# Two graph-attention layers on 4096 nodes with residual sums and row normalisation

A Trainium2 kernel in raw Bass, and a series of changes to it. Each change is traced through the code, then its result is given.

The kernel makes five sweeps over 32 tiles of 128 nodes: sweeps 0 and 1 for the first layer, sweeps 2 to 4 for the second. Sync streams adjacency tiles into a four-slot ring, act and dve score, exponentiate, mask or scale them, and pe accumulates 129-column blocks, the last column being the denominator, three to a bank in six PSUM banks. Dve computes reciprocal factors, then dve and act read the banks out, while pool adds residuals, takes the -0.5 powers and normalises the first layer's rows. The dictionaries `plan0`, `plan1` and `plan2` place the per-group stages between tiles, and counting semaphores order every engine, `Chain` doing so for steps on one engine. Finished groups pass through the four-slot buffer `fin` to `out`, and a guarded branch recomputes all rows when any node is counted as far.

## The inputs

The reference program's inputs, by name, type and shape:

~~~text
x: float32 [4096, 128]
adj: float32 [4096, 4096]
L0_gnn_weight: float32 [128, 128]
L0_gnn_a_l: float32 [128]
L0_gnn_a_r: float32 [128]
L0_gnn_b: float32 [128]
L1_gnn_w: float32 [128, 128]
L1_gnn_w_a: float32 [128, 2]
L1_gnn_a: float32 [4, 1]
~~~

## The kernel

This version passes the check below. Parts that the changes do not touch are left out, as marked.

~~~python
from contextlib import ExitStack
import numpy as np
import concourse.bass as bass
from concourse import mybir
ALU = mybir.AluOpType
ACT = mybir.ActivationFunctionType
F32 = mybir.dt.float32
F16 = mybir.dt.float16
BF16 = mybir.dt.bfloat16
I8 = mybir.dt.int8
I32 = mybir.dt.int32
AX = mybir.AxisListType
P = 128
N = 4096
D = 128
DA = D + 1
DV = D + 2
TILES = N // P
HALF = N // 2
HB = HALF // P
QB = HB // 2
RING = 4
STEP = 2 * RING
TURNS = TILES // RING
AHEAD = 2
BANK = 512
PER_BANK = BANK // DA
BANKS = -(-HB // PER_BANK)
SLOTS = BANKS * PER_BANK
H_GROUPS = -(-TILES // 3)
START = H_GROUPS + 1
GROUP = 4
GROUPS = TILES // GROUP
FIN = 4
A_GROUPS = GROUPS // 2
ACT_SLOT = 2
RESIDENT = TILES // 2
SWEEPS0 = 2
L1 = 2
SLOPE = 0.2
EPS = 1e-5
TINY = 1e-12
LOG2E = 1.4426950408889634
LN2_HI = 355.0 / 512.0
LN2_LO = -2.12194440e-4
EXPONENT = 1 << 23
EXP_MASK = 0x7F800000
V_SCALE = 13
W_WIDTHS = [D + 2, D, D, D, D, P, 2, P, 1]
W_AT = [sum(W_WIDTHS[:k]) for k in range(len(W_WIDTHS) + 1)]
W_COLS = W_AT[-1]
NEG_INF = -1e18
WARM_UP = 12
TE_LOW, TE_HIGH = 47.0, 187.0
class Chain:
    def __init__(self, eng, sem, call, per):
        self.eng, self.sem, self.call, self.per, self.k = eng, sem, call, per, 0
    def inc(self, ins):
        self.k += 1
        ins.then_inc(self.sem, 1)
    def wait(self):
        self.eng.wait_ge(self.sem, self.call * self.per + self.k)
    def step(self, ins):
        self.inc(ins)
        self.wait()
    def end(self):
        assert self.k == self.per, (self.k, self.per)
class Tile:
    def __init__(self, w, base, i=0, step=0):
        self.w, self.base = w, base
        self.fixed = step == 0
        self.jt = base + i * step
        self.n = w * TILES + self.jt
        self.slot = base % RING
        self.turn = w * TURNS + base // RING + i * (step // RING)
        self.resident = base % 2 == 1
        self.half = base // 2 + i * (step // 2)
        self.again_slot = base // 2 % RING
        self.again_turn = base // STEP + i * (step // STEP)
        self.first = self.fixed and base == 0
        self.last = self.fixed and base == TILES - 1
        self.at = (i, step)
    def ahead(self, k):
        if self.fixed and self.base + k >= TILES:
            return Tile(self.w + 1, self.base + k - TILES)
        return Tile(self.w, self.base + k, *self.at)
def turns(eng, w, lo, hi, tile, step=RING, before=None):
    with eng.Fori(0, (hi - lo) // step) as i:
        for u in range(step):
            if before and u % RING == 0:
                before(i * (step // RING) + u // RING)
            tile(Tile(w, lo + u, i, step))
def build(nc, adjT, adj, xT, x, weights_d, out):
    with ExitStack() as ctx:
        def sb(name, shape, dt=F32):
            return ctx.enter_context(nc.sbuf_tensor(name, shape, dt))
        def sem(name):
            return ctx.enter_context(nc.semaphore(name))
# ... lines 99 to 102 left out
        V = sb("V", [P, TILES * 2 * DV], F16)
# ... lines 104 to 124 left out
        den = sb("den", [P, SLOTS])
        coef = sb("coef", [P, SLOTS])
        none = sb("none", [P, SLOTS])
        stats = sb("stats", [P, GROUP, 6])
        scratch = sb("scratch", [P, 2])
        mv = [sb(f"mv{k}", [P, GROUP, 2]) for k in range(2)]
        veps = [sb(f"veps{k}", [P, GROUP]) for k in range(2)]
        rstd = [sb(f"rstd{k}", [P, GROUP]) for k in range(2)]
        shift = [sb(f"shift{k}", [P, GROUP]) for k in range(2)]
        t_stats = sb("t_stats", [P, QB, 6])
        t_mv = sb("t_mv", [P, QB, 2])
        t_veps = sb("t_veps", [P, QB])
        t_rstd = sb("t_rstd", [P, QB])
        t_half_neg = sb("t_half_neg", [P, QB])
        half_neg = t_half_neg[:, 0:GROUP]
        x1n = sb("x1n", [P, GROUP, D])
        x1T = sb("x1T", [P, GROUP * P])
        xsum = sb("xsum", [P, GROUPS])
        xtot = sb("xtot", [P, 1])
        hmean = sb("hmean", [P, D])
        k_int = sb("k_int", [P, GROUP], I32)
        u1 = sb("u1", [P, GROUP])
        u2 = sb("u2", [P, GROUP])
        rj = sb("rj", [P, GROUP])
# ... lines 149 to 176 left out
        acc = ctx.enter_context(nc.psum_tensor("acc", [P, BANKS, BANK], F32))
        ps_t = ctx.enter_context(nc.psum_tensor("ps_t", [P, BANK], F32))
        ps_h = ctx.enter_context(nc.psum_tensor("ps_h", [P, BANK], F32))
        small = [ps_t, ps_h]
        def el_bank(c):
            return acc[:, c % BANKS, :]
        def acc_of(block, bank0=0):
            c = block % PER_BANK * DA
            return acc[:, bank0 + block // PER_BANK, c:c + DA]
        def den_of(bank0, lo, hi):
            return acc[:, bank0 + lo:bank0 + hi, 0:PER_BANK * DA].rearrange(
                "p k (s c) -> p k s c", c=DA)[:, :, :, D]
        def by_bank(t, lo, hi):
            return t[:, lo * PER_BANK:hi * PER_BANK].rearrange("p (k s) -> p k s", s=PER_BANK)
        w_in = sem("w_in")
# ... lines 192 to 209 left out
        masked = sem("masked")
        scaled_v = sem("scaled_v")
        scaled_a = sem("scaled_a")
        tile_used = sem("tile_used")
        first_done = sem("first_done")
        coef_done = sem("coef_done")
        freed_v = sem("freed_v")
        freed_a = sem("freed_a")
        y0_added = sem("y0_added")
        own = {k: sem(f"own_{k}") for k in ("y", "var", "pow", "parts", "mask", "coef", "stats", "tail", "mean", "k", "far")}
        var_done = sem("var_done")
        rstd_done = sem("rstd_done")
        norm_done = sem("norm_done")
        x1_kept = sem("x1_kept")
        t_done = sem("t_done")
        t_copied = sem("t_copied")
        h_done = sem("h_done")
        u_done = sem("u_done")
        r_done = sem("r_done")
# ... lines 229 to 263 left out
        g_acc = sem("g_acc")
        g_var = sem("g_var")
        g_pow = sem("g_pow")
        g_row = sem("g_row")
        g_stored = sem("g_stored")
        BLOCKS = [HB, HB, HB, QB, QB]
        COL0 = [0, HALF, 0, HALF, HALF + QB * P]
        BANK0 = [0, 0, 0, 0, BANKS // 2]
        NBANKS = [-(-n // PER_BANK) for n in BLOCKS]
        FIRST = [BANKS // 2, BANKS // 2, BANKS // 2, 1, NBANKS[-1]]
        DVE_BANKS = [[0, 1, 2], [0, 1, 2], [0, 2, 4], [0], range(NBANKS[-1])]
        ACT_BANKS = [[k for k in range(n) if k not in d] for n, d in zip(NBANKS, DVE_BANKS)]
        SHARE = len(DVE_BANKS[0]) * PER_BANK
        def read_before(banks, w, bank=None):
            return sum(len(banks[v]) for v in range(w)) + (banks[w].index(bank) + 1 if bank is not None else 0)
        def blocks_of(w, bank):
            return range(bank * PER_BANK, min((bank + 1) * PER_BANK, BLOCKS[w]))
        def obuf_row(w, n):
            return n + (QB if w == L1 + 2 else 0)
        def tiles_used(eng, t):
            if t.w or t.base >= RING:
                eng.wait_ge(tile_used, t.n - RING + 1)
        def slot_free1(eng, t):
            if t.w == L1 and t.base < RING:
                eng.wait_ge(masked, t.n - RING + 1)
            else:
                eng.wait_ge(tile_used, t.n - RING + 1)
        def adj_arrived(eng, t):
            eng.wait_ge(adj_in[t.slot], 16 * (t.turn + 1))
        def scores_by_act(t):
            return t.slot == ACT_SLOT
        def cols_of(w):
            return slice(COL0[w], COL0[w] + BLOCKS[w] * P)
        plan0 = {e: {} for e in ("pe", "act", "dve")}
        plan1 = {e: {} for e in ("pe", "act", "dve")}
        def at(plan, tile, stage, g):
            plan.setdefault(tile, []).append((stage, g))
        for k in range(A_GROUPS):
            b0 = 1 + 6 * k
            at(plan0["dve"], b0 + 1, "variance", k)
            at(plan0["pe"], b0 + 2, "turn", k)
            at(plan0["act"], b0 + 5, "copy_T", k)
            at(plan0["pe"], b0 + 4, "project", k)
            at(plan0["dve"], b0 + 6, "powers", k)
            at(plan0["act"], b0 + 8, "exp_r", k)
            at(plan0["dve"], b0 + 8, "parts", k)
            at(plan0["act"], b0 + 10, "high", k)
            at(plan0["dve"], b0 + 10, "low", k)
            b1, g = 6 * k, A_GROUPS + k
            at(plan1["dve"], b1, "variance", g)
            at(plan1["pe"], b1 + 3, "turn", g)
            at(plan1["act"], b1 + 6, "copy_T", g)
            at(plan1["pe"], b1 + 5, "project", g)
            at(plan1["dve"], b1 + 8, "powers", g)
            at(plan1["act"], b1 + 9, "exp_r", g)
            at(plan1["dve"], b1 + 10, "parts", g)
            at(plan1["act"], b1 + 10, "high", g)
            at(plan1["dve"], b1 + 11, "low", g)
        plan2 = {e: {} for e in ("act", "dve")}
        for k in range(3):
            b2 = 6 + 8 * k
            at(plan2["dve"], b2, "last_y", k)
            at(plan2["dve"], b2 + 2, "last_var", k)
            at(plan2["dve"], b2 + 4, "last_shift", k)
            at(plan2["act"], b2 + 7, "finish", k)
        for p in (plan0["dve"], plan1["dve"], plan2["dve"]):
            for tile in p:
                p[tile].sort(key=lambda s: s[1])
        def rows_out(g):
            return (out.rearrange("(t p) d -> p t d", p=P)[:, g * GROUP:(g + 1) * GROUP, :],
                    fin[:, g % FIN * GROUP:(g % FIN + 1) * GROUP, :])
        def last_rows(g):
            if g < HB // GROUP:
                return obuf[:, g * GROUP:(g + 1) * GROUP, :], g * GROUP
            g -= HB // GROUP
            return obuf[:, g * GROUP:(g + 1) * GROUP, :], g % (QB // GROUP) * GROUP
        block = ctx.enter_context(nc.Block())
        @block.sync
        def _(sp):
            def load_xT(c):
                sp.dma_start(xT_sb[:, c * 1024:(c + 1) * 1024],
                             xT[:, c * 1024:(c + 1) * 1024]).then_inc(xT_in[c], 16)
            def load(t):
                tiles_used(sp, t)
                sp.dma_start(adj_ring[:, t.slot, :],
                             adjT[t.w, bass.ds(t.jt, 1), :, :].rearrange("a p n -> p (a n)"))\
                  .then_inc(adj_in[t.slot], 16)
            sp.dma_start(weights[:, :], weights_d).then_inc(w_in, 16)
            load_xT(0)
            load_xT(1)
# ... lines 354 to 356 left out
            for jt in range(1, RING):
                load(Tile(0, jt))
            sp.dma_start(xs[:, :, :], x.rearrange("(t p) d -> p t d", p=P)).then_inc(x_in, 16)
            turns(sp, 0, RING, TILES, load)
            turns(sp, 1, 0, TILES, load)
            def load_again(t):
                if t.w == L1 and t.base < STEP:
                    sp.wait_ge(tile_used, L1 * TILES - RING + t.again_slot + 1)
                else:
                    sp.wait_ge(scaled_v, (t.w - L1) * RESIDENT + t.half - RING + 1)
                off = COL0[t.w] % HALF
                cols = BLOCKS[t.w] * P
# ... lines 369 to 371 left out
            def even(t):
                if not t.resident:
                    load_again(t)
            for jt in range(STEP):
                even(Tile(L1, jt))
            turns(sp, L1, STEP, TILES, even, STEP)
            turns(sp, L1 + 1, 0, TILES, even, STEP)
            turns(sp, L1 + 2, 0, TILES, even, STEP)
            sp.wait_ge(last_done, 1)
            sp.dma_start(*rows_out(GROUPS - 2)).then_inc(stored[(GROUPS - 2) % FIN], 16)
            for s in range(FIN):
                sp.wait_ge(stored[s], 16 * (GROUPS // FIN))
            sp.wait_ge(flag_done, 2)
            far_nodes = sp.value_load(flag[0:1, 0:1], min_val=0, max_val=N)
            with sp.If(far_nodes > 0):
                with sp.Fori(0, TILES) as t:
                    sp.wait_ge(g_e, t * 3 + 2)
                    sp.dma_start(adj_row, adj.rearrange("(t p) n -> t p n", p=P)[bass.ds(t, 1), :, :]
                                 .rearrange("a p n -> p (a n)")).then_inc(g_adj, 16)
                    sp.wait_ge(g_row, t + 1)
                    sp.dma_start(out.rearrange("(t p) d -> t p d", p=P)[bass.ds(t, 1), :, :]
                                 .rearrange("a p d -> p (a d)"), g_out[:, :]).then_inc(g_stored, 16)
        @block.gpsimd
        def _(pool):
            pool.memset(ones[:, :], 1.0).then_inc(consts, 1)
            pool.memset(zeros[:, :], 0.0).then_inc(consts, 1)
            pool.memset(fe[:, :, :], 1.0).then_inc(consts, 1)
            pool.memset(t_half_neg[:, :], -0.5).then_inc(consts, 1)
            pool.wait_ge(x_in, 16)
            pool.wait_ge(w_in, 16)
            pool.tensor_tensor(xs[:, :, :], xs[:, :, :],
                               bb.unsqueeze(1).to_broadcast([P, TILES, D]), ALU.add).then_inc(xb_done, 1)
            pool.wait_ge(consts, 4)
            pool.wait_ge(xb_done, 1)
            def add_share(w):
                pool.wait_ge(freed_a, read_before(ACT_BANKS, w + 1))
                ys = xs[:, w * HB + SHARE:(w + 1) * HB, :]
                pool.tensor_tensor(ys, ys, read0[:, 0:HB - SHARE, :], ALU.add).then_inc(y0_added, 1)
            def rsqrt(c, k=0):
                c.step(pool.tensor_tensor(rstd[k][:, :], veps[k][:, :], half_neg[:, :], ALU.pow))
            def keep(g):
                pool.wait_ge(norm_done, g + 1)
                pool.tensor_copy(xs[:, g * GROUP:(g + 1) * GROUP, :], x1n[:, :, :]).then_inc(x1_kept, 1)
            for g in range(GROUPS):
                pool.wait_ge(var_done, g + 1)
# ... lines 417 to 420 left out
                for k in range(GROUP):
                    ins = pool.tensor_scalar(x1n[:, k, :], xs[:, g * GROUP + k, :], mv[0][:, k, 0:1],
                                             rstd[0][:, k:k + 1], ALU.subtract, ALU.mult)
                ins.then_inc(norm_done, 1)
                if g % A_GROUPS == 0:
                    add_share(g // A_GROUPS)
                keep(g)
            def add_x1(g):
                w = L1 + (g >= HB // GROUP)
                pool.wait_ge(freed_v, read_before(DVE_BANKS, w + 1))
                pool.wait_ge(freed_a, read_before(ACT_BANKS, w + 1))
                rows = last_rows(g)[0]
                pool.tensor_tensor(rows, rows, xs[:, g * GROUP:(g + 1) * GROUP, :], ALU.add)\
                    .then_inc(x1_added, 1)
            def last_rsqrt(g):
                pool.wait_ge(y_done, g + 1)
                rsqrt(Chain(pool, rstd_done, GROUPS + g, 1), g % 2)
            add_x1(0)
            for g in range(4):
                if g < 3:
                    add_x1(g + 1)
                last_rsqrt(g)
            add_x1(4)
            add_x1(5)
            for g in range(4, GROUPS - 2):
                last_rsqrt(g)
            pool.wait_ge(y_done, GROUPS - 1)
            c = Chain(pool, rstd_done, 2 * GROUPS - 2, 1)
            c.step(pool.tensor_tensor(t_rstd[:, :], t_veps[:, :], t_half_neg[:, :], ALU.pow))
            pool.wait_ge(flag_done, 2)
            far_nodes = pool.value_load(flag[0:1, 0:1], min_val=0, max_val=N)
            with pool.If(far_nodes > 0):
                with pool.Fori(0, TILES) as t:
                    pool.wait_ge(g_var, t + 1)
                    pool.tensor_tensor(rstd[0][:, :], veps[0][:, :], half_neg[:, :], ALU.pow).then_inc(g_pow, 1)
        @block.scalar
        def _(act):
            def copy_el(c):
                act.wait_ge(el_done, c + 1)
                act.activation(elb[c // 4][:, c % 4 * BANK:(c % 4 + 1) * BANK], el_bank(c), ACT.Copy)\
                   .then_inc(el_copied, 1)
            def exp_F(a):
                t0 = 3 * a
                n = min(3, TILES - t0)
                act.wait_ge(elr_copied, a + 1)
                act.activation(Fj[:, t0:t0 + n], elr[:, t0:t0 + n, 1], ACT.Exp, scale=SLOPE).then_inc(F_done, 1)
            def tile0(t):
                s = t.slot
                if scores_by_act(t):
                    if t.w or t.base >= RING:
                        act.wait_ge(masked, t.n - RING + 1)
                    act.activation(pair[:, s, :], elb[t.w], ACT.Relu, bias=elr[:, bass.ds(t.jt, 1), 1])\
                       .then_inc(scored_a, 1)
                    act.wait_ge(scored_a, t.turn + 1)
                else:
                    act.wait_ge(scored_v, t.turn * (RING - 1) + s - (s > ACT_SLOT) + 1)
                ins = act.activation(pair[:, s, :], pair[:, s, :], ACT.Exp, scale=1.0 - SLOPE)
                if t.resident:
# ... lines 479 to 482 left out
            def read_out(w, parts=(0, 1)):
                if w == 1:
                    act.wait_ge(y0_added, 1)
                if w > L1:
                    act.wait_ge(norm_done, GROUPS + (2 if w == L1 + 1 else 4))
                for bank in ACT_BANKS[w]:
                    if (bank >= FIRST[w]) not in parts:
                        continue
                    act.wait_ge(coef_done, 2 * w + 1 + (bank >= FIRST[w]))
                    for n in blocks_of(w, bank):
                        dst = read0[:, n - SHARE, :] if w < L1 else obuf[:, obuf_row(w, n), :]
                        ins = act.activation(dst, acc_of(n, BANK0[w])[:, 0:D],
                                             ACT.Relu if w >= L1 else ACT.Copy, scale=coef[:, n:n + 1])
                    ins.then_inc(freed_a, 1)
            def copy_T(g):
                act.wait_ge(t_done, g + 1)
                if g:
                    act.wait_ge(h_done, g)
                act.activation(x1T[:, :], ps_t[:, :], ACT.Identity,
                               accum_out=xsum[:, g:g + 1]).then_inc(t_copied, 1)
            def exp_r(g):
                act.wait_ge(u_done, g + 1)
                act.activation(rj[:, :], u2[:, :], ACT.Exp).then_inc(r_done, 1)
            def high(g):
                act.wait_ge(q_done, g + 1)
                for k in range(GROUP):
                    ins = act.activation(V_v[:, g * GROUP + k, 0:D], ps_h[:, k * P:(k + 1) * P],
                                         ACT.Copy, scale=q[:, k:k + 1])
                ins.then_inc(hi_done, 1)
            stages = {"copy_T": copy_T, "exp_r": exp_r, "high": high}
            def scale(t):
                if not t.resident:
                    return
                slot_free1(act, t)
                act.activation(pair16[:, t.slot, 0:BLOCKS[t.w] * P],
                               signs[:, bass.ds(t.half, 1), cols_of(t.w)].rearrange("p a n -> p (a n)"),
                               ACT.Relu, scale=pj_f[:, bass.ds(t.jt, 1)]).then_inc(scaled_a, 1)
# ... lines 520 to 544 left out
            for jt in range(TILES):
                if jt == 3:
                    read_out(1)
                for stage, g in plan1["act"].get(jt, []):
                    stages[stage](g)
                if jt >= HB and jt % GROUP == 0:
                    act.wait_ge(p_done, (jt - HB) // GROUP + 2)
                scale(Tile(L1, jt))
            def finish(g):
                last = g == GROUPS - 1
                to, by = (shift[0], t_rstd[:, GROUP:QB]) if last else (shift[g % 2], rstd[g % 2])
                rows = last_rows(g)[0]
                act.wait_ge(shift_done, g + 1 - last)
                if g >= FIN:
                    act.wait_ge(stored[g % FIN], 16 * (g // FIN))
                for n in range(GROUP):
                    ins = act.activation(fin[:, g % FIN * GROUP + n, :], rows[:, n, :], ACT.Identity,
                                         bias=to[:, n:n + 1], scale=by[:, n:n + 1])
                ins.then_inc(norm_done, 1)
                act.wait_ge(norm_done, GROUPS + g + 1 - last)
                act.dma_start(*rows_out(g)).then_inc(stored[g % FIN], 16)
            for w in (L1 + 1, L1 + 2):
                scale(Tile(w, 1))
                if w == L1 + 1:
                    read_out(w - 1, (0,))
                scale(Tile(w, 3))
                read_out(w - 1, (1,) if w == L1 + 1 else (0, 1))
                for jt in range(RING, TILES):
                    for stage, k in plan2["act"].get(jt, []):
                        finish(k + (w - L1 - 1) * 3)
                    scale(Tile(w, jt))
            act.wait_ge(norm_done, GROUPS + 4)
            act.wait_ge(coef_done, 2 * (L1 + 2) + 1)
            for n in range(QB):
                act.activation(obuf[:, QB + n, :], hmean[:, :], ACT.Copy, scale=none[:, n:n + 1])\
                   .then_inc(means_done, 1)
            finish(GROUPS - 1)
            act.wait_ge(flag_done, 2)
            far_nodes = act.value_load(flag[0:1, 0:1], min_val=0, max_val=N)
            with act.If(far_nodes > 0):
                with act.Fori(0, GROUPS) as g:
                    act.wait_ge(g_t, g + 1)
                    act.activation(x1T[:, :], ps_t[:, :], ACT.Copy).then_inc(g_tc, 1)
                    act.wait_ge(g_f, g + 1)
                    act.activation(fb[:, bass.ds(g * BANK, BANK)], acc[:, 0, :], ACT.Copy).then_inc(g_fc, 1)
                    act.wait_ge(g_h, g + 1)
                    act.activation(hfull[:, bass.ds(g * GROUP, GROUP), :],
                                   acc[:, 1, :].rearrange("p (k d) -> p k d", d=D), ACT.Copy).then_inc(g_hc, 1)
                with act.Fori(0, TILES) as t:
                    act.wait_ge(g_e, t * 3 + 5)
# ... lines 595 to 601 left out
        def _(dve):
# ... lines 603 to 605 left out
            dve.wait_ge(wa_copied, 2)
            dve.wait_ge(consts, 3)
            dve.tensor_scalar(walb[:, :], ones[:, :], w0[:, D:D + 1], None, ALU.mult).then_inc(wa_copied, 1)
            dve.wait_ge(wa_done, 2)
            dve.tensor_copy(wf[:, :], ps_t[:, 16:17]).then_inc(wa_copied, 1)
            def copy_elr(a):
                t0 = 3 * a
                n = min(3, TILES - t0)
                ps = small[a % 2][:, 0:n * (D + 2)].rearrange("p (t c) -> p t c", c=D + 2)
                dve.wait_ge(h0_done, a + 1)
                dve.tensor_copy(elr[:, t0:t0 + n, :], ps[:, :, D:D + 2]).then_inc(elr_copied, 1)
            def weigh_h(a):
                t0 = 3 * a
                n = min(3, TILES - t0)
                ps = small[a % 2][:, 0:n * (D + 2)].rearrange("p (t c) -> p t c", c=D + 2)
                dve.wait_ge(F_done, a + 1)
                dve.tensor_tensor(haug[:, t0:t0 + n, 0:D], ps[:, :, 0:D],
                                  Fj[:, t0:t0 + n].unsqueeze(2).to_broadcast([P, n, D]), ALU.mult)
                dve.tensor_copy(haug[:, t0:t0 + n, D], Fj[:, t0:t0 + n]).then_inc(haug_done, 1)
            def score(t):
                if scores_by_act(t) or t.w == L1:
                    return
                if t.w or t.base >= RING:
                    dve.wait_ge(masked, t.n - RING + 1)
                dve.tensor_scalar(pair[:, t.slot, :], elb[t.w], elr[:, bass.ds(t.jt, 1), 1], 0.0,
                                  ALU.add, ALU.max).then_inc(scored_v, 1)
            def mask(t):
                s = t.slot
                dve.wait_ge(exped, t.n + 1)
                adj_arrived(dve, t)
                dve.scalar_tensor_tensor(out=adj_ring[:, s, :], in0=adj_ring[:, s, :], scalar=0.0,
                                         in1=pair[:, s, :], op0=ALU.not_equal, op1=ALU.mult)\
                   .then_inc(masked, 1)
            def tile0(t):
                score(t.ahead(AHEAD))
                mask(t)
            def factors(w, part):
                lo, hi = (0, FIRST[w]) if part == 0 else (FIRST[w], NBANKS[w])
                c = Chain(dve, own["coef"], 2 * w + part, 3)
                d, fac = by_bank(den, lo, hi), by_bank(coef, lo, hi)
                dens = den_of(BANK0[w], lo, hi)
                if part == 0:
                    if hi < NBANKS[w]:
                        dve.wait_ge(first_done, w + 1)
                    else:
                        dve.wait_ge(tile_used, TILES * (w + 1))
                    if w:
                        dve.wait_ge(freed_a, read_before(ACT_BANKS, w))
                else:
                    dve.wait_ge(tile_used, TILES * (w + 1))
                if w < L1:
                    f = by_bank(fe[:, w, :], lo, hi)
                    c.step(dve.tensor_tensor(d, dens, f, ALU.mult))
                    c.step(dve.tensor_scalar(d, d, TINY, None, ALU.max))
                    c.step(dve.reciprocal(d, d))
                    dve.tensor_tensor(fac, d, f, ALU.mult).then_inc(coef_done, 1)
                else:
                    empty = by_bank(none, lo, hi)
                    c.step(dve.tensor_scalar(empty, dens, 0.0, None, ALU.is_equal))
                    c.step(dve.tensor_tensor(d, dens, empty, ALU.add))
                    c.step(dve.reciprocal(fac, d))
                    dve.memset(scratch[:, 0:1], 0.0).then_inc(coef_done, 1)
                c.end()
            def read_out(w, between=None):
                def read(banks, part):
                    dve.wait_ge(coef_done, 2 * w + 1 + part)
                    for bank in banks:
                        for n in blocks_of(w, bank):
                            rows, factor = acc_of(n, BANK0[w])[:, 0:D], coef[:, n:n + 1]
                            if w < L1:
                                y = xs[:, w * HB + n, :]
                                ins = dve.scalar_tensor_tensor(out=y, in0=rows, scalar=factor, in1=y,
                                                               op0=ALU.mult, op1=ALU.add)
                            else:
                                ins = dve.tensor_scalar(obuf[:, obuf_row(w, n), :], rows, factor, 0.0,
                                                        ALU.mult, ALU.max)
                        ins.then_inc(freed_v, 1)
                early = 2 if w <= L1 else 1
                factors(w, 0)
                if w > L1:
                    dve.wait_ge(norm_done, GROUPS + (2 if w == L1 + 1 else 4))
                read(DVE_BANKS[w][:early], 0)
                if between:
                    between()
                factors(w, 1)
                read(DVE_BANKS[w][early:], 1)
            def moments(c, rows, k=0):
                dve.memset(scratch[:, 0:1], 0.0)
                for n in range(GROUP):
                    ins = dve.bn_stats(stats[:, n, :], rows(n))
                c.step(ins)
                dve.memset(scratch[:, 1:2], 0.0)
                for n in range(GROUP):
                    ins = dve.bn_aggr(mv[k][:, n, :], stats[:, n, :])
                c.step(ins)
# ... lines 701 to 731 left out
            def parts(g):
                c = Chain(dve, own["parts"], g, 2)
                rows = V_v[:, g * GROUP:(g + 1) * GROUP, :]
                dve.wait_ge(r_done, g + 1)
                dve.tensor_tensor(q[:, :], rj[:, :], hinv[:, :].bitcast(F32), ALU.mult).then_inc(q_done, 1)
                dve.wait_ge(q_done, g + 1)
                c.step(dve.tensor_copy(rows[:, :, D], q[:, :]))
                c.step(dve.tensor_tensor(rows[:, :, DV + D], q[:, :], rows[:, :, D], ALU.subtract))
                c.end()
            def low(g):
                dve.wait_ge(hi_done, g + 1)
                for k in range(GROUP):
                    row = V_v[:, g * GROUP + k, :]
                    ins = dve.scalar_tensor_tensor(out=row[:, DV:DV + D], in0=ps_h[:, k * P:(k + 1) * P],
                                                   scalar=q[:, k:k + 1], in1=row[:, 0:D],
                                                   op0=ALU.mult, op1=ALU.subtract)
                ins.then_inc(v_done, 1)
# ... lines 749 to 777 left out
            dve.wait_ge(elr_copied, H_GROUPS)
            turns(dve, 0, START, TILES - RING, tile0, STEP)
            for jt in range(TILES - RING, TILES):
                if jt == TILES - AHEAD:
                    dve.wait_ge(el_copied, N // BANK)
                tile0(Tile(0, jt))
            dve.wait_ge(fe_done, 2)
            dve.wait_ge(xb_done, 1)
            for jt in range(TILES):
                if jt == 1:
                    read_out(0)
                for stage, g in plan0["dve"].get(jt, []):
                    stages[stage](g)
                if jt == 26:
                    dve.wait_ge(u_done, A_GROUPS)
                    dve.tensor_reduce(kpart[:, :], kf[:, 0:HB], AX.X, ALU.max).then_inc(k_part, 1)
                if jt == 30:
                    dve.wait_ge(k_row, 1)
                    dve.tensor_reduce(k1[:, :], ps_t[0:1, 0:P], AX.X, ALU.max).then_inc(k_one, 1)
                tile0(Tile(1, jt))
            c = Chain(dve, own["k"], 0, 1)
# ... lines 799 to 801 left out
            dve.wait_ge(p_done, 1)
            def scale(t):
                if t.resident:
                    return
                slot_free1(dve, t)
                s, cols = t.again_slot, BLOCKS[t.w] * P
                dve.wait_ge(again_in[s], 16 * ((t.w - L1) * (TILES // STEP) + t.again_turn + 1))
                dve.tensor_scalar(pair16[:, t.slot, 0:cols], adj_ring[:, s, 0:cols], 0.0,
                                  pj_f[:, bass.ds(t.jt, 1)], ALU.is_gt, ALU.mult).then_inc(scaled_v, 1)
            scale(Tile(L1, 0))
            scale(Tile(L1, 2))
            read_out(1)
            for jt in range(TILES):
                for stage, g in plan1["dve"].get(jt, []):
                    stages[stage](g)
                if jt >= RING:
                    if jt >= HB and jt % GROUP == 0:
                        dve.wait_ge(p_done, (jt - HB) // GROUP + 2)
                if jt == 28:
                    dve.wait_ge(t_copied, GROUPS)
                    dve.tensor_reduce(xtot[:, :], xsum[:, :], AX.X, ALU.add).then_inc(mean_in, 1)
                    dve.wait_ge(mean_in, 1)
                    dve.tensor_scalar(xmb[:, :], ones[:, :], xtot[:, 0:1], 1.0 / N, ALU.mult, ALU.mult)\
# ... lines 825 to 828 left out
            dve.wait_ge(mean_mm, 1)
            dve.tensor_scalar(hmean[:, :], ps_t[:, 0:P], 0.0, None, ALU.max).then_inc(mean_done, 1)
            dve.wait_ge(mean_done, 1)
            c = Chain(dve, own["far"], 0, 3)
            dve.tensor_scalar(far[:, 0, :], te[:, :], TE_HIGH, None, ALU.is_gt)
            c.step(dve.tensor_scalar(far[:, 1, :], te[:, :], TE_LOW, None, ALU.is_lt))
            c.step(dve.tensor_reduce(far_any[:, :], far[:, :, :], AX.XY, ALU.add))
            dve.sem_inc(far_done, 1)
            def row_of(v, n):
                return v[:, bass.ds(n, 1), :].rearrange("p a d -> p (a d)")
            def last_y(g):
                rows, n0 = last_rows(g)
                c = Chain(dve, own["stats"], g, 1)
                dve.wait_ge(x1_added, g + 1)
                for n in range(GROUP):
                    ins = dve.scalar_tensor_tensor(out=rows[:, n, :], in0=hmean[:, :],
                                                   scalar=none[:, n0 + n:n0 + n + 1],
                                                   in1=rows[:, n, :], op0=ALU.mult, op1=ALU.add)
                c.step(ins)
                dve.memset(scratch[:, 0:1], 0.0)
                for n in range(GROUP):
                    ins = dve.bn_stats(stats[:, n, :], rows[:, n, :])
                ins.then_inc(stats_done, 1)
                c.end()
            def last_var(g):
                c = Chain(dve, own["mean"], g, 1)
                k = g % 2
                dve.wait_ge(stats_done, g + 1)
                if g >= 2:
                    dve.wait_ge(norm_done, GROUPS + g - 1)
                dve.memset(scratch[:, 1:2], 0.0)
                for n in range(GROUP):
                    ins = dve.bn_aggr(mv[k][:, n, :], stats[:, n, :])
                c.step(ins)
                dve.tensor_scalar(veps[k][:, :], mv[k][:, :, 1], EPS, None, ALU.add).then_inc(y_done, 1)
                c.end()
            def last_shift(g):
                k = g % 2
                dve.wait_ge(rstd_done, GROUPS + g + 1)
                dve.scalar_tensor_tensor(out=shift[k][:, :], in0=mv[k][:, :, 0], scalar=-1.0, in1=rstd[k][:, :],
                                         op0=ALU.mult, op1=ALU.mult).then_inc(shift_done, 1)
            stages = {"last_y": last_y, "last_var": last_var, "last_shift": last_shift}
            for w in (L1 + 1, L1 + 2):
                scale(Tile(w, 0))
                read_out(w - 1, lambda: scale(Tile(w, 2)))
                for jt in range(RING, TILES):
                    for stage, k in plan2["dve"].get(jt, []):
                        stages[stage](k + (w - L1 - 1) * 3)
                    scale(Tile(w, jt))
                if w == L1 + 2:
                    dve.wait_ge(far_sum, 1)
                    dve.tensor_copy(flag[:, :], ps_t[0:1, 256:257]).then_inc(flag_done, 1)
            c = Chain(dve, own["tail"], 0, 4)
            factors(L1 + 2, 0)
            rows = obuf[:, QB:HB, :]
            dve.wait_ge(coef_done, 2 * (L1 + 2) + 1)
            for n in range(QB):
                dve.wait_ge(means_done, n + 1)
                ins = dve.scalar_tensor_tensor(out=rows[:, n, :], in0=acc_of(n, BANK0[-1])[:, 0:D],
                                               scalar=coef[:, n:n + 1], in1=rows[:, n, :],
                                               op0=ALU.mult, op1=ALU.max)
            c.step(ins)
            c.step(dve.tensor_tensor(rows, rows, xs[:, TILES - QB:TILES, :], ALU.add))
            dve.memset(scratch[:, 0:1], 0.0)
            for n in range(QB):
                ins = dve.bn_stats(t_stats[:, n, :], rows[:, n, :])
            c.step(ins)
            dve.memset(scratch[:, 1:2], 0.0)
            for n in range(QB):
                ins = dve.bn_aggr(t_mv[:, n, :], t_stats[:, n, :])
            c.step(ins)
            dve.tensor_scalar(t_veps[:, :], t_mv[:, :, 1], EPS, None, ALU.add).then_inc(y_done, 1)
            c.end()
            dve.wait_ge(rstd_done, 2 * GROUPS - 1)
            dve.scalar_tensor_tensor(out=shift[0][:, :], in0=t_mv[:, GROUP:QB, 0], scalar=-1.0,
                                     in1=t_rstd[:, GROUP:QB], op0=ALU.mult, op1=ALU.mult).then_inc(shift_done, 1)
            dve.wait_ge(stored[(GROUPS - 2) % FIN], 16)
            for n in range(GROUP):
                ins = dve.tensor_scalar(fin[:, (GROUPS - 2) % FIN * GROUP + n, :], rows[:, n, :],
                                        t_mv[:, n, 0:1], t_rstd[:, n:n + 1], ALU.subtract, ALU.mult)
            ins.then_inc(last_done, 1)
            dve.wait_ge(flag_done, 1)
            for s in range(FIN):
                dve.wait_ge(stored[s], 16 * (GROUPS // FIN))
            dve.sem_inc(flag_done, 1)
            far_nodes = dve.value_load(flag[0:1, 0:1], min_val=0, max_val=N)
            with dve.If(far_nodes > 0):
                dve.tensor_scalar(wfb[:, :], ones[:, :], wf[:, 0:1], None, ALU.mult).then_inc(g_w, 1)
                dve.tensor_copy(x1n[:, :, :], xs[:, 0:GROUP, :]).then_inc(g_x, 1)
                with dve.Fori(0, GROUPS - 1) as g:
                    dve.wait_ge(g_hc, g + 1)
                    dve.tensor_copy(x1n[:, :, :], xs[:, bass.ds(g * GROUP + GROUP, GROUP), :]).then_inc(g_x, 1)
                dve.wait_ge(g_hc, GROUPS)
                dve.memset(scratch[:, :], 0.0).then_inc(g_e, 1)
                dve.wait_ge(g_e, 1)
                dve.memset(scratch[:, :], 0.0).then_inc(g_e, 1)
                dve.sem_inc(g_stored, 16)
                with dve.Fori(0, TILES) as t:
# ... lines 927 to 930 left out
                    c.step(dve.tensor_scalar(t_row, adj_row, 0.0, NEG_INF, ALU.is_le, ALU.mult))
                    dve.tensor_tensor(e_row, e_row, t_row, ALU.add).then_inc(g_e, 1)
                    dve.wait_ge(g_e, t * 3 + 3)
                    dve.tensor_reduce(g_max[:, :], e_row, AX.X, ALU.max, negate=True).then_inc(g_e, 1)
                    dve.wait_ge(g_e, t * 3 + 4)
                    dve.memset(scratch[:, 0:1], 0.0).then_inc(g_e, 1)
                    dve.wait_ge(g_exp, t + 1)
                    dve.wait_ge(g_acc, t + 1)
# ... lines 939 to 962 left out
            def el_rows(c):
                if c >= BANKS:
                    pe.wait_ge(el_copied, c - BANKS + 1)
                pe.matmul(el_bank(c), walb[:, :], xT_sb[:, c * BANK:(c + 1) * BANK],
                          start=True, stop=True).then_inc(el_done, 1)
# ... lines 968 to 990 left out
            def clear(bank):
                pe.matmul(acc[:, bank, 0:PER_BANK * DA], zeros[:, 0:P], zeros[:, :], start=True, stop=False,
                          skip_group_check=True)
            def bank_ready(w, bank):
                if w == 0:
                    pe.wait_ge(el_copied, N // BANK)
                else:
                    last = min(w, SWEEPS0 + 1) - 1
                    sem_, banks = (freed_v, DVE_BANKS) if bank in DVE_BANKS[last] else (freed_a, ACT_BANKS)
                    pe.wait_ge(sem_, read_before(banks, last, bank))
# ... lines 1001 to 1012 left out
            def turn(g):
                pe.wait_ge(norm_done, g + 1)
                if g:
                    pe.wait_ge(u_done, g)
                if g == A_GROUPS:
                    pe.wait_ge(p_done, 1)
                for k in range(GROUP):
                    ins = pe.transpose(ps_t[:, k * P:(k + 1) * P], x1n[:, k, :], ident)
                ins.then_inc(t_done, 1)
# ... lines 1022 to 1120 left out
def kernel(x, adj, L0_gnn_weight, L0_gnn_a_l, L0_gnn_a_r, L0_gnn_b, L1_gnn_w, L1_gnn_w_a, L1_gnn_a):
# ... lines 1122 to 1138 left out
    args = [nc.dram_tensor(k, v.shape, mybir.dt.from_np(v.dtype), kind="ExternalInput").ap()
            for k, v in arrays.items()]
    out = nc.dram_tensor("rows_out", (N, D), F32, kind="ExternalOutput").ap()
# ... lines 1142 to 1145 left out
~~~

## The check

Each version is built for the chip and then run in the instruction-level simulator with its race detector on. The run must end, and the outputs must be finite and agree with the reference within bounds. A version can fail by a data race (a PSUM bank conflict among them), a semaphore race, a deadlock, NaN or inf, wrong values, a read of memory that it has not written, or a refusal by the build. The simulator fills memory that was never written with NaN and refuses most reads of bytes that still belong to an earlier tile.

## Change 1, to the kernel above

~~~diff
--- before.py
+++ after.py
@@ -216,7 +216,8 @@
         freed_v = sem("freed_v")
         freed_a = sem("freed_a")
         y0_added = sem("y0_added")
-        own = {k: sem(f"own_{k}") for k in ("y", "var", "pow", "parts", "mask", "coef", "stats", "tail", "mean", "k", "far")}
+        own = {k: sem(f"own_{k}")
+               for k in ("var", "pow", "parts", "mask", "coef", "stats", "tail", "mean", "k", "far")}
         var_done = sem("var_done")
         rstd_done = sem("rstd_done")
         norm_done = sem("norm_done")
@@ -378,7 +379,7 @@
             turns(sp, L1 + 1, 0, TILES, even, STEP)
             turns(sp, L1 + 2, 0, TILES, even, STEP)
             sp.wait_ge(last_done, 1)
-            sp.dma_start(*rows_out(GROUPS - 2)).then_inc(stored[(GROUPS - 2) % FIN], 16)
+            sp.dma_start(*rows_out(GROUPS - 1)).then_inc(stored[(GROUPS - 1) % FIN], 16)
             for s in range(FIN):
                 sp.wait_ge(stored[s], 16 * (GROUPS // FIN))
             sp.wait_ge(flag_done, 2)
~~~

The change drops the `own["y"]` semaphore and makes sync's store after `last_done` send `rows_out(GROUPS - 1)` instead of `rows_out(GROUPS - 2)`. Two things are to be checked: whether each group's rows leave `fin` exactly once, after the slot sent has been written, and whether every `stored[s]` reaches `16 * (GROUPS // FIN)`.

`finish` handles groups 0 to 5 and 7: act writes `fin` slot `g % FIN`, waits for `norm_done`, and stores that slot. Group 6 is normalised by dve's tail into slot 2, and the last of those four instructions raises `last_done`. Sync's store directly after `sp.wait_ge(last_done, 1)` now takes `rows_out(7)`, whose source is slot 3, rows 12 to 15 of `fin`.

Slot 3 is written by act's four Identity activations in `finish(GROUPS - 1)`. They start once dve has raised `shift_done` to 7, which happens before dve's own slot 2 writes, so act and dve then run side by side. Act's writes raise `norm_done`; `last_done` is dve's and says nothing about these writes. The DMA can read slot 3 while act is still writing it, a data race on `fin`.

The second place is broken too. Group 7 is sent twice and group 6 never, so `stored[3]` heads for 48 while `stored[2]` stays at 16 against 32. That wait stands after sync's store, so the race is met first.

Verdict: it fails with a data race.

Result: the version failed with a data race.

~~~text
RaceCondition: Single-core race (core 0)
READ(haug) without proper synchronization with prior op WRITE(haug) which is Activation instruction #294, but this READ is only synchronized with Activation instructions through #293. The current op is SDMA packets on HWDGE queue of SP (qSPDynamicHW) engines 0,1,2,3,4,5,6,7,8,9,10,11,12,13,14,15 (#118 on engine 0).
Prior Instruction I-1144 : ACT Activation wait:S[stored3]>=16 out=[dt.float32@haug_set+3612:[[4128, 128], [1, 128]]] in=[dt.float32@haug_set+1548:[[4128, 128], [1, 128]], dt.float32@shift0_set:[[4, 128], [1, 1]], dt.float32@t_rstd_set+4:[[8, 128], [1, 1]], 0] func=ActivationFunctionType.Identity 
[cut]
~~~

## Change 2, to the kernel above

~~~diff
--- before.py
+++ after.py
@@ -216,7 +216,8 @@
         freed_v = sem("freed_v")
         freed_a = sem("freed_a")
         y0_added = sem("y0_added")
-        own = {k: sem(f"own_{k}") for k in ("y", "var", "pow", "parts", "mask", "coef", "stats", "tail", "mean", "k", "far")}
+        own = {k: sem(f"own_{k}")
+               for k in ("var", "pow", "parts", "mask", "coef", "stats", "tail", "mean", "k", "far")}
         var_done = sem("var_done")
         rstd_done = sem("rstd_done")
         norm_done = sem("norm_done")
@@ -270,8 +271,8 @@
         COL0 = [0, HALF, 0, HALF, HALF + QB * P]
         BANK0 = [0, 0, 0, 0, BANKS // 2]
         NBANKS = [-(-n // PER_BANK) for n in BLOCKS]
-        FIRST = [BANKS // 2, BANKS // 2, BANKS // 2, 1, NBANKS[-1]]
-        DVE_BANKS = [[0, 1, 2], [0, 1, 2], [0, 2, 4], [0], range(NBANKS[-1])]
+        FIRST = [BANKS // 2, BANKS // 2, BANKS // 2, 1, 1]
+        DVE_BANKS = [[0, 1, 2], [0, 1, 2], [0, 2, 4], [0], [0]]
         ACT_BANKS = [[k for k in range(n) if k not in d] for n, d in zip(NBANKS, DVE_BANKS)]
         SHARE = len(DVE_BANKS[0]) * PER_BANK
         def read_before(banks, w, bank=None):
@@ -321,7 +322,7 @@
             at(plan1["dve"], b1 + 11, "low", g)
         plan2 = {e: {} for e in ("act", "dve")}
         for k in range(3):
-            b2 = 6 + 8 * k
+            b2 = 8 + 7 * k
             at(plan2["dve"], b2, "last_y", k)
             at(plan2["dve"], b2 + 2, "last_var", k)
             at(plan2["dve"], b2 + 4, "last_shift", k)
~~~

The change splits the last sweep's banks in `FIRST` and `DVE_BANKS`, drops `own["y"]` and re-spaces the `plan2` stages. Two things are to be checked: whether `factors(L1 + 2, 0)` fills `coef` and `none` for all `QB` blocks that the tail uses, and whether every `acc` bank the tail reads has finished accumulating under the waits that precede the read.

`FIRST[L1 + 2]` becomes 1 while `NBANKS[-1]` is 3, so `factors(L1 + 2, 0)` has `lo, hi` equal to 0 and 1. `by_bank` then covers columns 0 to 2 of `coef` and `none`, yet the tail uses n = 0 to 7. Columns 3 to 7 still hold what `factors(L1 + 1, 1)` put into columns 3 to 8, so five blocks would take the wrong factors.

`BANK0[-1]` is 3, so blocks 0 to 2 lie in `acc` bank 3 and blocks 3 to 5 in bank 4. With `hi < NBANKS[w]`, part 0 waits for `first_done` at 5 in place of `tile_used` at 160. `factors` keeps the `tile_used` wait for part 1, the banks from `FIRST` on, and the tail calls only part 0. At n = 3 dve holds `coef_done` and `means_done`, raised by dve and act, and reads bank 4 while pe may still accumulate there.

The Trainium skill's PSUM page calls a TensorE write beside a VectorE access in one bank and quadrant a collision, whatever the bytes. It strikes at that read; the stale factors would show only when outputs are compared.

Verdict: it fails with a data race.

Result: the version failed with a data race.

~~~text
PsumBankConflict: PSUM bank conflict (core 0): DVE READ(acc) and the earlier PE WRITE(acc) both use PSUM bank 4, partitions 0-31, and nothing orders them: the earlier instruction is PE instruction #3247 and engine DVE is only synchronized with PE instructions through #3241. Two engines may not access one 2048-byte PSUM bank within the same 32-partition quadrant at the same time, reads included and whether or not their bytes overlap (here partitions 0-127 on PE and 0-127 on DVE): the bank is one single-ported RAM per partition and the hardware does not arbitrate. On trn2 the NEFF runs to completion and NRT reports TRAINIUM_NC_ERROR_TYPE_PSUM_COLLISION (NRT_EXEC_COMPLETED_WITH_ERR, code 1004), a colliding read can return corrupted data and a colliding Activation or DVE write is mostly dropped; measured for every pairing of a PE write, an Activation read or write and a DVE read or write in one block, clean across quadrants and across banks. Order the two with a semaphore wait, or put them on different banks. (neuron-cc's scheduler fences such pairs, in a pass concourse does not run; Tile serializes the accesses to each PSUM bank.)
[cut]
~~~

## Change 3, to the kernel above

~~~diff
--- before.py
+++ after.py
@@ -216,7 +216,8 @@
         freed_v = sem("freed_v")
         freed_a = sem("freed_a")
         y0_added = sem("y0_added")
-        own = {k: sem(f"own_{k}") for k in ("y", "var", "pow", "parts", "mask", "coef", "stats", "tail", "mean", "k", "far")}
+        own = {k: sem(f"own_{k}")
+               for k in ("var", "pow", "parts", "mask", "coef", "stats", "tail", "mean", "k", "far")}
         var_done = sem("var_done")
         rstd_done = sem("rstd_done")
         norm_done = sem("norm_done")
@@ -321,7 +322,7 @@
             at(plan1["dve"], b1 + 11, "low", g)
         plan2 = {e: {} for e in ("act", "dve")}
         for k in range(3):
-            b2 = 6 + 8 * k
+            b2 = 8 + 7 * k
             at(plan2["dve"], b2, "last_y", k)
             at(plan2["dve"], b2 + 2, "last_var", k)
             at(plan2["dve"], b2 + 4, "last_shift", k)
~~~

The change removes `own["y"]` from the semaphores and starts the `plan2` stages at tiles 8, 15 and 22 instead of 6, 14 and 22. Two things are to be checked: whether no remaining `Chain` uses `own["y"]`, and whether `last_y`, `last_var`, `last_shift` and `finish` at their new tiles wait only for increments that do not depend on later work of the waiting engine.

`own` keeps `var`, `pow`, `parts`, `mask`, `coef`, `stats`, `tail`, `mean`, `k` and `far`. The printed chains index `coef`, `parts`, `k`, `far`, `stats` in `last_y`, `mean` in `last_var` and `tail` at the end. Each of these lookups finds its semaphore in the shorter dictionary.

The dve stages now stand at tiles 8, 15, 22, then 10, 17, 24 and 12, 19, 26; act's `finish` stands at 15, 22 and 29. At act tile 15, odd tiles through 13 are scaled, while dve at tile 12 has needed `tile_used` only through tile 6. So `shift_done` arrives, and the other two stops have the same spacing.

In return, `last_var(2)` at tile 24 needs `norm_done` 9 from `finish(0)` at 15. `last_var(3)` and `last_var(4)` need `finish(1)` and `finish(2)` of the sweep before, and `last_var(5)` at 24 needs `finish(3)` at 15. Pool's `add_x1(4)` needs `y_done` 4 from tile 10, ahead of `last_y(4)` at 15. Every wait points to earlier work, so no circle forms.

Verdict: it passes the check.

Result: the version passed the check.

## Change 4, on top of change 3

~~~diff
--- before.py
+++ after.py
@@ -397,7 +397,7 @@
             pool.memset(ones[:, :], 1.0).then_inc(consts, 1)
             pool.memset(zeros[:, :], 0.0).then_inc(consts, 1)
             pool.memset(fe[:, :, :], 1.0).then_inc(consts, 1)
-            pool.memset(t_half_neg[:, :], -0.5).then_inc(consts, 1)
+            pool.memset(half_neg[:, :], -0.5).then_inc(consts, 1)
             pool.wait_ge(x_in, 16)
             pool.wait_ge(w_in, 16)
             pool.tensor_tensor(xs[:, :, :], xs[:, :, :],
~~~

The change makes the pool's `-0.5` memset write through the view `half_neg` instead of the whole of `t_half_neg`. Two things are to be checked: whether every column of `t_half_neg` that the pow into `t_rstd` reads has been written, and whether the memset still covers all of `half_neg` and brings `consts` to 4 before `rsqrt` uses it.

`t_half_neg` is declared `[P, QB]`, eight columns, and `half_neg` is `t_half_neg[:, 0:GROUP]`, its first four. The memset that fills the tensor with -0.5 now writes columns 0 to 3 and gives columns 4 to 7 nothing. After `pool.wait_ge(y_done, GROUPS - 1)` the pool issues the pow into `t_rstd[:, :]`, with `t_veps[:, :]` as base and `t_half_neg[:, :]` as exponent. That operand spans all eight columns, so half of it is memory that was not written.

The second place holds. `half_neg[:, :]` covers exactly the four columns that `rsqrt` uses, and the memset still carries `then_inc(consts, 1)`. With `ones`, `zeros` and `fe` it is the fourth increment, and pool waits for `consts` at 4 before its loop over groups.

Every `rsqrt` call therefore reads filled columns, and the first read of the empty ones is the tail's pow. The harm is real on a chip as well: `t_rstd[:, GROUP:QB]` scales group 7, and its exponents would be leftover bytes.

Verdict: it reads memory that it has not written, or goes out of bounds.

Result: the version read memory that it had not written, or went out of bounds.

~~~text
RuntimeError: Attempt to read data for sbuf tensor t_half_neg (id: 40) accessed memory that's partially uninitialized
~~~

## Change 5, on top of change 3

~~~diff
--- before.py
+++ after.py
@@ -313,7 +313,7 @@
             b1, g = 6 * k, A_GROUPS + k
             at(plan1["dve"], b1, "variance", g)
             at(plan1["pe"], b1 + 3, "turn", g)
-            at(plan1["act"], b1 + 6, "copy_T", g)
+            at(plan1["act"], b1 + 5, "copy_T", g)
             at(plan1["pe"], b1 + 5, "project", g)
             at(plan1["dve"], b1 + 8, "powers", g)
             at(plan1["act"], b1 + 9, "exp_r", g)
~~~

The change runs act's `copy_T` one tile earlier in each `plan1` group, at `b1 + 5`. Two things are to be checked: whether pe can raise `t_done` and `h_done` to the counts `copy_T` waits for without any tile that act scales afterwards, and whether the previous group's reads of `x1T` are finished when `copy_T` overwrites it.

`copy_T(g)` with g = 4 + k now stands at act tile b1 + 5, before act scales that tile; act has scaled the odd tiles through b1 + 3. `turn(g)` is listed at pe tile b1 + 3, so reaching it takes no later act tile. Its waits are `norm_done` at g + 1, `u_done` at g and, for g = 4, `p_done` at 1. `norm_done` follows `var_done` from dve tile b1. `u_done` at g concerns `powers(g - 1)`, at dve tile b1 + 2 or, for g = 4, tile 25 of the sweep before. Dve gets there with even tiles through b1 scaled, which takes `tile_used` only through tile b1 - 4.

`h_done` at g concerns `project(g - 1)`, at pe tile b1 - 1, or tile 23 of the sweep before for g = 4. Both counts are due before act's tile b1 + 5, so no circle arises.

For `x1T`, the `h_done` and `t_done` waits stand inside `copy_T`, ahead of the activation, and hold at any tile. On act, `high(g - 1)` at b1 + 4, or tile 29 of the sweep before for g = 4, still precedes the call and `exp_r(g)` at b1 + 9 still follows it.

Verdict: it passes the check.

Result: the version passed the check.

## Change 6, on top of change 3

~~~diff
--- before.py
+++ after.py
@@ -785,7 +785,7 @@
             dve.wait_ge(fe_done, 2)
             dve.wait_ge(xb_done, 1)
             for jt in range(TILES):
-                if jt == 1:
+                if jt == 0:
                     read_out(0)
                 for stage, g in plan0["dve"].get(jt, []):
                     stages[stage](g)
~~~

The change moves dve's `read_out(0)` from before tile 1 to before tile 0 of the second sweep. Two things are to be checked: whether `first_done` and `tile_used` reach the counts that `factors(0, 0)` and `factors(0, 1)` wait for without dve's mask of that tile 0, and whether pe clears each `acc` bank only after its `freed_v` or `freed_a` increment.

Before the loop of the second sweep, dve has run `mask` for all 32 tiles of sweep 0, and `score(t.ahead(AHEAD))` at tiles 30 and 31 has scored `Tile(1, 0)` and `Tile(1, 1)`. `factors(0, 0)` waits for `first_done` at 1 and `factors(0, 1)` for `tile_used` at 32; both counts belong to sweep 0, whose masked tiles are all issued. With w = 0 the `freed_a` wait is skipped, so dve waits for nothing from act's second sweep. `fe_done` and `xb_done` are waited for above the loop, so `fe` and `xs` are ready. The mask of `Tile(1, 0)` feeds none of these counts and simply follows the read-out.

For the clears, `bank_ready(1, bank)` takes `last` as 0. It waits for `freed_v` at 1, 2, 3 on banks 0, 1, 2 and for `freed_a` at 1, 2, 3 on banks 3, 4, 5. Dve attaches each `freed_v` increment to the last block read of a bank, in the order 0, 1, 2, and act does the same with `freed_a`. These counts order pe behind each read whatever tile dve calls `read_out(0)` at, so every bank is free when pe reuses it.

Verdict: it passes the check.

Result: the version passed the check.
